# A change to a kernel

A Trainium2 kernel in raw Bass. Each change is traced through the code before it is run; then its result is given, and at the end why.

## The inputs

From the reference program:

~~~python
kernel_name = 'mk_adaln_d2_jaxref_r8_abd6d9'
~~~

The reference program's inputs, by name, type and shape:

~~~text
L0_attn_x: float32 [1, 1024, 256]
L0_attn_Wq: float32 [2048, 256]
L0_attn_Wk: float32 [512, 256]
L0_attn_Wv: float32 [512, 256]
L0_attn_Wo: float32 [256, 2048]
L0_attn_q_scale: float32 [128]
L0_attn_k_scale: float32 [128]
L0_ffn_w_gate: float32 [256, 64]
L0_ffn_w_shared_up: float32 [256, 128]
L0_ffn_w_shared_down: float32 [64, 256]
L0_ffn_w_up: float32 [64, 256, 64]
L0_ffn_w_down: float32 [64, 32, 256]
L0_c: float32 [1, 256]
L0_wmod: float32 [256, 1536]
L1_attn_log_A_diag: float32 [128]
L1_attn_B_mat: float32 [128, 256]
L1_attn_C_mat: float32 [256, 128]
L1_attn_D_vec: float32 [256]
L1_attn_ln_w: float32 [256]
L1_attn_ln_b: float32 [256]
L1_ffn_gate_weight: float32 [8, 256]
L1_ffn_gate_up_proj: float32 [8, 1024, 256]
L1_ffn_down_proj: float32 [8, 256, 512]
L1_c: float32 [1, 256]
L1_wmod: float32 [256, 1536]
~~~

## The kernel

This version passes the check below. Parts that the changes do not touch are left out, as marked.

~~~python
import concourse.bass as bass
from concourse import mybir
from contextlib import ExitStack
F32 = mybir.dt.float32
F32R = mybir.dt.float32r
BF16 = mybir.dt.bfloat16
I32 = mybir.dt.int32
U32 = mybir.dt.uint32
ALU = mybir.AluOpType
ACT = mybir.ActivationFunctionType
AX = mybir.AxisListType
P = 128
T, D = 1024, 256
NT = T // P
KC = D // P
NG, HPG, HD = 4, 4, 128
# ... lines 17 to 34 left out
PHASES = 2 * NG
# ... lines 36 to 47 left out
NUNITS = 3
# ... lines 49 to 129 left out
def program(nc, x_d, w_attn_d, w_out_d, qk_scale_d, gate0_d, ffn0_d, c_d, wmod_d, const_d,
            ssm_vec_d, bmat_d, cmat_d, lnwb_d, gate1_d, gate_up_d, down1_d, out_d, wt0_d, rows1_d, pairs1_d):
    ctx = ExitStack()
    def sem(name):
        return ctx.enter_context(nc.semaphore(name))
    def keep(name, shape, dt=F32):
        return ctx.enter_context(nc.sbuf_tensor(name, shape, dt))
    with ctx:
        x = keep("x", [P, NT, D])
        ident = keep("ident", [P, P])
        mask_b = keep("mask_b", [P, P], BF16)
        ident_b = keep("ident_b", [P, P], BF16)
        before_b = keep("before_b", [P, P], BF16)
        ones_b = keep("ones_b", [P, P], BF16)
        iota = keep("iota", [P, P])
        iota128 = keep("iota128", [P, NB1])
        row_id = keep("row_id", [P, 1])
        modc = keep("modc", [P, 2, 8])
        opc = keep("opc", [P, 2, 8])
        csb = keep("csb", [P, 4, P])
        gates = keep("gates", [P, 4, D])
        one = keep("one", [P, 1])
        ccol = keep("ccol", [P, 4])
        cth = keep("cth", [P, 4])
        csil = keep("csil", [P, 4])
        qks = keep("qks", [P, 2])
# ... lines 156 to 161 stand in the diff
        def stage(*specs):
            with ExitStack() as s:
                return [s.enter_context(nc.sbuf_tensor(name, shape, dt)) for name, shape, dt in specs]
        (hT_hi, hT_lo) = stage(("hT_hi", [P, KC, T], F32R), ("hT_lo", [P, KC, T], F32R))
        (xg, xgT, hidT, yo) = stage(
            ("xg", [P, NXG, D], F32), ("xgT", [P, 2, KC, SLOTS1], F32), ("hidT", [P, 2, H1 // P, SLOTS1], F32),
            ("yo", [P, NYO, D], F32))
        keep("under_hT", [P, 2 * KC * T])
        first_layer = ExitStack()
        def weights(name, shape, dt=F32):
            return first_layer.enter_context(nc.sbuf_tensor(name, shape, dt))
        wqkv_hi = weights("wqkv_hi", [P, KC, QKV], F32R)
        wo_hi = weights("wo_hi", [P, HPG, D], F32R)
        (wqkv_raw,) = stage(("wqkv_raw", [P, KC, QKV], F32))
        (wqkv_lo,) = stage(("wqkv_lo", [P, KC, QKV], F32R))
        weights("under_wqkv", [P, KC, QKV])
        (wo_raw,) = stage(("wo_raw", [P, HPG, D], F32))
# ... lines 179 to 241 left out
        xn_of = [xn_a, xn_b, xn_b, xn_b]
        ps = ctx.enter_context(nc.psum_tensor("ps", [P, 8, 512], F32))
        (setup_loaded, x_loaded, consts_ready, c_tanh, c_ready, mod_done, mod_ready, vec_step, ln_normed,
# ... lines 245 to 248 left out
         wo_scaled, y_added, kv_projected, key_sums, keys_copied, q_sums, r_spread, r_copied, o_normed) = [sem(n) for n in (
            "setup_loaded x_loaded consts_ready c_tanh c_ready mod_done mod_ready vec_step ln_normed "
# ... lines 251 to 254 left out
            "wo_scaled y_added kv_projected key_sums keys_copied q_sums r_spread r_copied o_normed").split()]
        (gate_loaded, logits_done, logits_exp, shifted, sel_ready, counted, wc_ready,
         wc_transposed, wT_ready, wT_stored, w_ready, up_done, tanh_done, silu_done, gated, weighted,
         hid_hi_done, hid_lo_done, down_done, ssm_loaded, a_step, u_done, scanned, hc_done, z_ready,
         z_transposed, stored) = [sem(n) for n in (
            "gate_loaded logits_done logits_exp shifted sel_ready counted wc_ready "
            "wc_transposed wT_ready wT_stored w_ready up_done tanh_done silu_done gated weighted "
            "hid_hi_done hid_lo_done down_done ssm_loaded a_step u_done scanned hc_done z_ready "
            "z_transposed stored").split()]
        w_raw_in = [sem(f"w_raw_in{b}") for b in range(NB)]
        wbc_in = [sem(f"wbc_in{b}") for b in range(NB)]
        w_high = sem("w_high")
        xg_in = [sem(f"xg_in{b}") for b in range(NXG)]
        yo_out = [sem(f"yo_out{b}") for b in range(NYO)]
        y_in = [sem(f"y_in{b}") for b in range(4)]
        (w1_loaded, rows_stored, chosen_ready, counted1, map_ready, mapped, slots_ready, owners_ready, xg_transposed,
         xgT_ready, gate_done, value_done, tanh1_done, fa1_done, hid1_done, hid_transposed, hidT_ready, expert_done,
         y_ready, y_summed) = [sem(n) for n in (
            "w1_loaded rows_stored chosen_ready counted1 map_ready mapped slots_ready owners_ready xg_transposed "
# ... lines 274 to 279 stand in the diff
        mod1_loaded = sem("mod1_loaded")
        mod_copied = sem("mod_copied")
        banks_marked = sem("banks_marked")
        x_in_sum = sem("x_in_sum")
        x_kept = sem("x_kept")
        gates1_ready = sem("gates1_ready")
        x_shifted = sem("x_shifted")
        x_out = sem("x_out")
        FF = [dict(total=1 + IT0, base=0, wused=(0,) * NB, cused=(-1,) + (0,) * (NB - 1), reuse=NB)]
        def walk(eng, f, body, start=0):
            for pos in range(start, FF[f]["total"]):
                body(pos, pos // NB, pos)
        block = ctx.enter_context(nc.Block())
        @block.sync
        def _(sp):
            sp.dma_start(ccol[:], c_d).then_inc(setup_loaded, 16)
            sp.dma_start(const[:], const_d).then_inc(setup_loaded, 16)
            sp.dma_start(wmod[:, :, 0:2 * D], wmod_d[:, 0, :, 0:2 * D]).then_inc(first_mod_loaded, 16)
            sp.dma_start(qks[:], qk_scale_d).then_inc(setup_loaded, 16)
            sp.dma_start(wqkv_raw[:], w_attn_d[0]).then_inc(wqkv_raw_in, 16)
            sp.dma_start(wmod[:, :, 2 * D:], wmod_d[:, 0, :, 2 * D:]).then_inc(rest_mod_loaded, 16)
            sp.dma_start(wo_raw[:], w_out_d[0]).then_inc(wo_raw_in, 16)
            for g in range(NG):
                if g < NG - 1:
                    sp.wait_ge(projected, g * NT + NT)
                    sp.dma_start(wqkv_raw[:], w_attn_d[g + 1]).then_inc(wqkv_raw_in, 16)
                if g > 0:
                    sp.wait_ge(wo_done, g * 4)
                    sp.dma_start(wo_raw[:], w_out_d[g]).then_inc(wo_raw_in, 16)
            def load_weights(f, src, pos, low):
                if low >= FF[f]["reuse"]:
                    sp.wait_ge(w_ready, pos + (FF[f]["base"] - NB + 1))
                sp.dma_start(w_raw[:, low % NB, :], src[pos]).then_inc(w_raw_in[low % NB], 16)
            def load_combine(f, row, pos, low):
                if low >= FF[f]["reuse"]:
                    sp.wait_ge(weighted, pos * 2 + 2 * (FF[f]["base"] - NB + 1))
                sp.dma_start(wbc[:, low % NB, :], row).then_inc(wbc_in[low % NB], 16)
            sp.wait_ge(y_added, 4 * NG)
            sp.dma_start(wgate[:], gate0_d).then_inc(gate_loaded, 16)
            for pos in range(NB):
                load_weights(0, ffn0_d, pos, pos)
            for kc in range(KC):
                sp.dma_start(wmod1[kc], wmod_d[:, 1, kc, :]).then_inc(mod1_loaded, 16)
            sp.dma_start(svec[:], ssm_vec_d).then_inc(ssm_loaded, 16)
            sp.dma_start(bT[:], bmat_d).then_inc(ssm_loaded, 16)
            sp.dma_start(cT[:], cmat_d).then_inc(ssm_loaded, 16)
            sp.dma_start(lnwb[:], lnwb_d.unsqueeze(0).to_broadcast([P, 2, D])).then_inc(ssm_loaded, 16)
            sp.dma_start(wgate1[:], gate1_d).then_inc(ssm_loaded, 16)
            sp.dma_start(wdn[:], down1_d).then_inc(w1_loaded, 16)
            sp.wait_ge(wT_ready, 1)
            sp.dma_start(wt0_d, wT[0:E0, :]).then_inc(wT_stored, 16)
            sp.wait_ge(wT_stored, 16)
            rows0 = wt0_d.rearrange("(i e) t -> i e t", e=EPT0)
            def tile0(pos, turn, low):
                if low >= NB:
                    load_weights(0, ffn0_d, pos, low)
                load_combine(0, rows0[pos - 1].unsqueeze(1).to_broadcast([EPT0, H0, T]), pos, low)
            walk(sp, 0, tile0, start=1)
            sp.wait_ge(down_done, 2 * (1 + IT0))
            for e in range(E1):
# ... lines 340 to 346 stand in the diff
            pairs1 = pairs1_d.rearrange("(k t p) d -> k p t d", k=TOPK1, p=P)
            for hf in range(2):
                for k in range(TOPK1):
                    sp.dma_start(y_pair[k][:, 4 * hf:4 * hf + 4, :],
                                 pairs1[k, :, 4 * hf:4 * hf + 4, :]).then_inc(y_in[2 * hf + k], 16)
            out_rows = out_d.rearrange("(t p) d -> p t d", p=P)
            for hf in range(2):
                sp.wait_ge(x_out, hf + 1)
                sp.dma_start(out_rows[:, 4 * hf:4 * hf + 4, :], x[:, 4 * hf:4 * hf + 4, :]).then_inc(stored, 16)
            sp.wait_ge(stored, 32)
        @block.gpsimd
        def _(pool):
            nc.gpsimd.memset(one[:], 1.0).then_inc(one_ready, 1)
            pool.wait_ge(one_ready, 1)
            def split(raw, hi, lo, raw_in, value, high, high_value, ready):
                pool.wait_ge(raw_in, value)
                nc.gpsimd.tensor_tensor(hi, raw, one[:].to_broadcast(list(raw.shape)) if len(raw.shape) == 2 else
                                        one[:].unsqueeze(2).to_broadcast(list(raw.shape)),
                                        ALU.mult).then_inc(high, 1)
                pool.wait_ge(high, high_value)
                nc.gpsimd.tensor_tensor(lo, raw, hi, ALU.subtract).then_inc(ready, 1)
            def outputs_low(m):
                pool.wait_ge(oT_hi_done, m + 1)
                nc.gpsimd.tensor_tensor(oT_lo[:, m % HPG, :], o_f[:], oT_hi[:, m % HPG, :],
                                        ALU.subtract).then_inc(oT_lo_done, 1)
            def normalise_keys(half):
                pool.wait_ge(keys_copied, 4 * half + 4)
                pool.wait_ge(qk_norm_step, half * NORM_STEPS + NORM_STEPS - 1)
                nc.gpsimd.tensor_tensor(k_f[:], k_f[:], rs_y[:, 16:20].unsqueeze(2).to_broadcast([P, 4, HD]),
                                        ALU.mult).then_inc(k_normed, 1)
            def output_weights(g):
                pool.wait_ge(wo_raw_in, 16 * g + 16)
                nc.gpsimd.tensor_tensor(wo_raw[:], wo_raw[:], gates[:, 0:1, :].to_broadcast([P, HPG, D]),
                                        ALU.mult).then_inc(wo_scaled, 1)
# ... lines 381 to 387 stand in the diff
                for m in range(2 * HPG * g - 2, 2 * HPG * g):
                    if m >= 0:
                        outputs_low(m)
                normalise_keys(2 * g + 1)
                outputs_low(2 * HPG * g)
                if g < NG - 1:
                    split(wqkv_raw[:], wqkv_hi[:], wqkv_lo[:], wqkv_raw_in, 16 * g + 32, wqkv_high, g + 2, wqkv_ready)
                outputs_low(2 * HPG * g + 1)
                output_weights(g)
                for m in range(2 * HPG * g + 2, 2 * HPG * g + 5):
                    outputs_low(m)
                if g < NG - 1:
                    normalise_keys(2 * g + 2)
                outputs_low(2 * HPG * g + 5)
            outputs_low(HEADS - 2)
            outputs_low(HEADS - 1)
            def ffn_weights(f):
                base, wused = FF[f]["base"], FF[f]["wused"]
                def tile(pos, turn, low):
                    b = low % NB
                    if low >= FF[f]["reuse"]:
                        pool.wait_ge(down_done, pos * 2 + 2 * (base - NB + 1))
                    pool.wait_ge(w_raw_in[b], turn * 16 + 16 * (wused[b] + 1))
                    down_rows = w_raw[:, b, 4 * P:]
                    nc.gpsimd.tensor_tensor(down_rows, down_rows, gates[:, 2 * f + 1, :],
                                            ALU.mult).then_inc(w_scaled, 1)
                    pool.wait_ge(w_scaled, pos + (base + 1))
                    pool.wait_ge(w_high, pos + 1)
# ... lines 416 to 422 stand in the diff
            nc.gpsimd.tensor_tensor(x_b[:], x[:], lnwb[:, 1:2, :].to_broadcast([P, NT, D]),
                                    ALU.add).then_inc(x_shifted, 1)
            pool.wait_ge(slots_ready, 1)
            pool.wait_ge(rows_stored, 32)
            ahead = NXG - 1
            for b in range(NB1 + ahead):
                if b < NB1:
                    if b >= NXG:
                        pool.wait_ge(xg_transposed, b - NXG + 1)
                    nc.gpsimd.indirect_dma_start(
                        out=xg[:, b % NXG, :], out_offset=None, in_=rows1_d,
                        in_offset=bass.IndirectOffsetOnAxis(ap=token_i[:, b:b + 1], axis=0)
                    ).then_inc(xg_in[b % NXG], 16)
                if b >= ahead:
                    d = b - ahead
                    pool.wait_ge(y_ready, d + 1)
                    nc.gpsimd.indirect_dma_start(
                        out=pairs1_d, out_offset=bass.IndirectOffsetOnAxis(ap=pair_i[:, d:d + 1], axis=0),
                        in_=yo[:, d % NYO, :], in_offset=None, bounds_check=TOPK1 * T - 1, oob_is_err=False
                    ).then_inc(yo_out[d % NYO], 16)
        @block.scalar
        def _(act):
            act.dma_start(x[:], x_d.rearrange("(t p) d -> p t d", p=P)).then_inc(x_loaded, 16)
            act.wait_ge(setup_loaded, 48)
            nc.scalar.activation(cth[:], ccol[:], ACT.Tanh, scale=0.5).then_inc(c_tanh, 1)
            nc.scalar.activation(ident[:], const[:, 0:P], ACT.Copy)
            nc.scalar.activation(ident_b[:], const[:, 0:P], ACT.Copy)
            nc.scalar.activation(mask_b[:], const[:, P:2 * P], ACT.Copy)
            nc.scalar.activation(before_b[:], const[:, 2 * P:3 * P], ACT.Copy)
# ... lines 452 to 457 stand in the diff
                    act.wait_ge(mod_ready, 1)
                for hf in range(2):
                    for kc in range(KC):
                        b = 2 * hf + kc
                        act.wait_ge(ln_transposed, 4 * n + b + 1)
                        cols = hT[:, kc, hf * 512:hf * 512 + 512]
                        nc.scalar.activation(cols, ps[:, 4 + b, :], ACT.Identity,
                                             bias=modc[:, layer, col + kc:col + kc + 1],
                                             scale=opc[:, layer, col + 2 + kc:col + 3 + kc]
                                             ).then_inc(h_full, 1)
                        if n >= 2:
                            continue
                        act.wait_ge(h_full, 4 * n + b + 1)
                        nc.scalar.activation(hT_hi[:, kc, hf * 512:hf * 512 + 512], cols,
# ... lines 472 to 477 stand in the diff
                m, g, c, h, qi = step_of(k)
                unit = UNIT_BASE[m] + u
                act.wait_ge(p_transposed, index + 1)
                if unit >= NUNITS:
                    act.wait_ge(pv_done, UNIT_FREE[unit - NUNITS])
                nc.scalar.activation(pT_hi[:, unit % NUNITS, 0:nb, qi * P:(qi + 1) * P],
                                     ps[:, ROTATING[place % 3], 0:nb * P].rearrange("p (j t) -> p j t", j=nb),
                                     ACT.Copy).then_inc(pT_hi_done, 1)
            def softmax_step(n):
                m, g, c, h, qi = step_of(n)
                w = blocks(n) * P
                pair = 2 * (n % 2)
                act.wait_ge(bias_ready, n + 1)
                if n >= 3:
                    act.wait_ge(p_transposed, STEP_TRANSPOSED[n - 3])
                nc.scalar.activation(prob[:, n % 3, 0:w],
                                     ps[:, pair:pair + 2, :].rearrange("p b k -> p (b k)")[:, 0:w], ACT.Exp,
                                     bias=negb[:, n % 2:n % 2 + 1], scale=rqs[:, 4 * c + qi, h:h + 1],
# ... lines 496 to 510 left out
            def queries_high(j, bank):
                act.wait_ge(q_transposed, j + 1)
                t = j % NT
                nc.scalar.activation(qT_hi[:, :, t * P:(t + 1) * P],
                                     ps[:, bank, :].rearrange("p (h t) -> p h t", h=HPG),
                                     ACT.Copy, scale=qks[:, 0:1]).then_inc(qT_hi_done, 1)
            def keys_high(half, bank):
                act.wait_ge(k_transposed, half + 1)
                nc.scalar.activation(kT_hi[:, half % 3, :], ps[:, bank, :], ACT.Copy,
                                     scale=qks[:, 1:2]).then_inc(kT_hi_done, 1)
# ... lines 521 to 552 left out
            def ffn(f):
# ... lines 554 to 559 left out
                def half_tanh(pos, low, hf):
# ... lines 561 to 563 left out
                    nc.scalar.activation(th[:, hf, :], ps[:, 4 + 2 * hf, :], ACT.Tanh,
                                         scale=0.5).then_inc(tanh_done, 1)
                weights_high(1)
                half_tanh(0, 0, 0)
                half_tanh(0, 0, 1)
                act.wait_ge(banks_marked, 2 * f + 1)
                for b in (0, 3):
                    nc.scalar.activation(ps[:, b, :], x[:, 2 * b:2 * b + 2, :].rearrange("p r d -> p (r d)"),
                                         ACT.Copy).then_inc(x_in_sum, 1)
                high(0, 0, 0, 0)
                def tile(pos, turn, low):
                    if pos + 1 < total:
                        weights_high(pos + 1)
                    for hf in range(2):
                        half_tanh(pos, low, hf)
                        if hf == 1:
                            high(pos, low, 0, 0)
                        elif low > 0:
                            high(pos, low, 1, 1)
# ... lines 583 to 598 stand in the diff
            def tokens_in(b):
                act.wait_ge(xg_transposed, b + 1)
                if b >= 2:
                    act.wait_ge(value_done, b - 1)
                for kc in range(KC):
                    nc.scalar.activation(xgT[:, b % 2, kc, :], ps[:, 0, kc * P:(kc + 1) * P], ACT.Identity,
                                         bias=modc[:, 1, 4 + kc:5 + kc],
                                         scale=opc[:, 1, 6 + kc:7 + kc]).then_inc(xgT_ready, 1)
            def hidden_in(b):
                act.wait_ge(hid_transposed, b + 1)
                if b >= 2:
                    act.wait_ge(expert_done, b - 1)
                nc.scalar.activation(hidT[:, b % 2, :, :].rearrange("p c s -> p (c s)"), ps[:, 1, :],
                                     ACT.Copy).then_inc(hidT_ready, 1)
            tokens_in(0)
            for b in range(NB1 + 1):
                if b < NB1:
# ... lines 616 to 618 left out
                    nc.scalar.activation(th1[:, b % 2, :], ps[:, 4 + b % 2, :], ACT.Tanh,
                                         scale=0.5).then_inc(tanh1_done, 1)
# ... lines 621 to 625 left out
        def _(dve):
# ... lines 627 to 631 left out
            def inverse_root(width, link_, first=0):
                s = slice(first, first + width)
                v, y, t = rs_in[:, s], rs_y[:, s], rs_t[:, s]
                link_(nc.vector.tensor_scalar(y.bitcast(I32), v.bitcast(I32), -0.5, RSQRT_SEED, ALU.mult, ALU.add))
                for _ in range(NEWTON):
                    link_(nc.vector.tensor_tensor(t, y, y, ALU.mult))
                    link_(nc.vector.scalar_tensor_tensor(t, t, -0.5, v, ALU.mult, ALU.mult))
                    link_(nc.vector.scalar_tensor_tensor(y, t, 1.5, y, ALU.add, ALU.mult))
            def idle_step():
                nc.vector.memset(idle[:], 0.0)
            def row_stats(src, tiles, link_, ready=lambda t: None, before=lambda: None):
                for t in tiles:
                    ready(t)
                    ins = nc.vector.bn_stats(stat[:, t, :], src(t))
                link_(ins)
                before()
                for t in tiles:
                    ins = nc.vector.bn_aggr(mv[:, t, :], stat[:, t, :])
                link_(ins)
# ... lines 651 to 656 stand in the diff
                                            ALU.subtract, ALU.mult).then_inc(ln_normed, 1)
            def signed_gates(rows, sign, size, layer):
                link(nc.vector.tensor_scalar(sign, rows, 0.0, 2.0, ALU.is_ge, ALU.mult))
                link(nc.vector.tensor_scalar(sign, sign, -1.0, None, ALU.add))
                link(nc.vector.scalar_tensor_tensor(size, rows, -1.0, rows, ALU.mult, ALU.max))
                link(nc.vector.scalar_tensor_tensor(gates[:, 2 * layer:2 * layer + 2, :], size, 0.25, sign,
                                                    ALU.max, ALU.mult))
            def split_input(n):
                hT = hT_of[n]
                for hf in range(2):
                    for kc in range(KC):
                        dve.wait_ge(h_hi, 4 * min(n, 2) + 2 * hf + kc + 1)
                        s = slice(hf * 512, hf * 512 + 512)
                        nc.vector.tensor_tensor(hT_lo[:, kc, s], hT[:, kc, s], hT_hi[:, kc, s],
                                                ALU.subtract).then_inc(h_lo, 1)
            dve.wait_ge(setup_loaded, 48)
            nc.vector.memset(ones_b[:], 1.0)
            dve.wait_ge(c_tanh, 1)
            link(nc.vector.scalar_tensor_tensor(csil[:], cth[:], 1.0, ccol[:], ALU.add, ALU.mult))
            link(nc.vector.tensor_scalar(csil[:], csil[:], 0.5, None, ALU.mult))
# ... lines 677 to 683 stand in the diff
            split_input(0)
            dve.wait_ge(mod_done, 2)
            nc.vector.tensor_copy(modc[:, 0, 4:8], ps[:, 2, 0:4])
            nc.vector.tensor_scalar(opc[:, 0, 4:8], ps[:, 2, 0:4], 1.0, None, ALU.add)
            nc.vector.tensor_copy(grow[:], ps[:, 1, :].rearrange("p (r d) -> p r d", r=2)).then_inc(mod_copied, 1)
            dve.wait_ge(mod_copied, 1)
            signed_gates(grow[:], gsgn[:], gmag[:], 0)
            norm_steps = [0]
            def norm_link(ins):
                norm_steps[0] += 1
                ins.then_inc(qk_norm_step, 1)
                dve.wait_ge(qk_norm_step, norm_steps[0])
            def norm_part(half, part):
                v, y, t = rs_in[:, 0:20], rs_y[:, 0:20], rs_t[:, 0:20]
                if part == 0:
                    dve.wait_ge(key_sums, 4 * half + 4)
                    dve.wait_ge(square_sums, 4 * half + 4)
# ... lines 701 to 707 left out
                else:
                    t0 = 4 * (half % 2)
                    norm_link(nc.vector.tensor_scalar(rqs[:, t0:t0 + 4, :].rearrange("p t h -> p (t h)"),
                                                      rs_y[:, 0:16], HD ** -0.5, None, ALU.mult))
# ... lines 712 to 724 left out
            def probs_low(index, detail, place):
# ... lines 726 to 729 left out
                dst = (slice(None), unit % NUNITS, slice(0, nb), slice(qi * P, (qi + 1) * P))
                nc.vector.tensor_tensor(pT_lo[dst],
                                        ps[:, ROTATING[place % 3], 0:nb * P].rearrange("p (j t) -> p j t", j=nb),
                                        pT_hi[dst], ALU.subtract).then_inc(pT_lo_done, 1)
# ... lines 734 to 754 left out
            def add_output(y, bank):
                dve.wait_ge(wo_done, y + 1)
                t0 = 2 * (y % 4)
                nc.vector.tensor_tensor(x[:, t0:t0 + 2, :], x[:, t0:t0 + 2, :],
                                        ps[:, bank, :].rearrange("p (r d) -> p r d", r=2), ALU.add).then_inc(y_added, 1)
            for n in range(FIRST, LAST):
# ... lines 761 to 776 left out
                        dve.wait_ge(r_spread, m - 1)
                    nc.vector.reciprocal(rinv[:, m % 2, :], rsum[:, m % 2, :]).then_inc(row_inv, 1)
                for kind, index, detail, place in BANK_AT[n]:
                    bank = ROTATING[place % 3]
                    if kind == "kv":
                        keys_values(index, bank)
                    elif kind == "q":
                        query_sums(index)
                    elif kind == "qt":
                        queries_low(index, bank)
                    elif kind == "kt":
                        keys_low(index, bank)
                    elif kind == "y":
                        add_output(index, bank)
                chain = norm_part_at(n)
                if chain is not None:
                    norm_part(*chain)
# ... lines 794 to 799 stand in the diff
                                      ).then_inc(wT_ready, 1)
            def ffn(f, width):
                base, total, cused = FF[f]["base"], FF[f]["total"], FF[f]["cused"]
                def low_half(pos, hf, back):
                    dve.wait_ge(hid_hi_done, pos * 2 + (2 * (base - back) + hf + 1))
                    nc.vector.tensor_tensor(hid_lo[:, hf, :], fc[:, hf, :], hid_hi[:, hf, :],
                                            ALU.subtract).then_inc(hid_lo_done, 1)
                def gate_half(pos, hf):
                    k1 = 2 * base + hf + 1
                    dve.wait_ge(tanh_done, pos * 2 + k1)
                    nc.vector.scalar_tensor_tensor(fa[:, hf, :], th[:, hf, :], 1.0, ps[:, 4 + 2 * hf, :],
                                                   ALU.add, ALU.mult).then_inc(silu_done, 1)
                    dve.wait_ge(silu_done, pos * 2 + k1)
                    nc.vector.tensor_tensor(fb[:, hf, :], fa[:, hf, :], ps[:, 5 + 2 * hf, :],
                                            ALU.mult).then_inc(gated, 1)
                def tile(pos, turn, low, gated_before=False):
                    buf = low % NB
# ... lines 817 to 825 left out
                                                    ALU.mult).then_inc(weighted, 1)
                        else:
                            dve.wait_ge(wbc_in[buf], turn * 16 + 16 * (cused[buf] + 1))
                            nc.vector.tensor_tensor(fc[:, hf, :], fb[:, hf, :],
                                                    wbc[:, buf, hf * 512:hf * 512 + 512],
                                                    ALU.mult).then_inc(weighted, 1)
                        if hf == 1:
                            low_half(pos, 0, 0)
                        elif low > 0:
                            low_half(pos, 1, 1)
                gate_half(0, 0)
                store_combine(f, width)
                gate_half(0, 1)
                dve.wait_ge(banks_marked, 2 * f + 2)
                nc.vector.tensor_copy(ps[:, 1:3, :], x[:, 2:6, :].rearrange("p (b r) d -> p b (r d)", b=2)
                                      ).then_inc(x_in_sum, 1)
                tile(0, 0, 0, gated_before=True)
# ... lines 843 to 849 stand in the diff
            dve.wait_ge(logits_exp, 1)
            link(nc.vector.tensor_copy(key[:], ps[:, 0, :].rearrange("p (t e) -> p t e", t=NT)))
            for t in range(NT):
                ins = nc.vector.max(top[:, t, :], key[:, t, :])
            link(ins)
            for t in range(NT):
                ins = nc.vector.max_index(topi[:, t, :], top[:, t, :], key[:, t, :])
            link(ins)
            last = top[:, :, TOPK0 - 1:TOPK0].to_broadcast([P, NT, E0])
            nc.vector.tensor_copy(topf[:], topi[:]).then_inc(vec_step, 1)
            steps[0] += 1
            nc.vector.tensor_tensor(eq[:], key[:], last, ALU.is_gt)
            nc.vector.tensor_tensor(wc[:], key[:], last, ALU.is_ge)
            dve.wait_ge(vec_step, steps[0])
            link(nc.vector.tensor_tensor(sel[:], iota[:, 0:E0].unsqueeze(1).to_broadcast([P, NT, E0]),
                                         topf[:, :, TOPK0 - 1:TOPK0].to_broadcast([P, NT, E0]), ALU.is_le))
            link(nc.vector.tensor_tensor(sel[:], sel[:], eq[:], ALU.max))
# ... lines 867 to 874 left out
            link(nc.vector.tensor_tensor(ws[:], ws[:], rsm[:, 2, :].unsqueeze(2).to_broadcast([P, NT, E0]),
                                         ALU.mult))
            dve.wait_ge(mod_done, 3)
            nc.vector.tensor_copy(modc[:, 1, :], ps[:, 1, 0:8])
            nc.vector.tensor_scalar(opc[:, 1, :], ps[:, 1, 0:8], 1.0, None, ALU.add)
            link(nc.vector.tensor_copy(key[:].rearrange("p t e -> p (t e)"), ps[:, 2, :]))
            dve.wait_ge(counted, 1)
            nc.vector.scalar_tensor_tensor(wc[:], ps[:, 3, :].rearrange("p (t e) -> p t e", t=NT), float(CAP),
                                           ws[:], ALU.is_lt, ALU.mult).then_inc(wc_ready, 1)
            ffn(0, E0)
            def gate_rows(t):
                return t[:].rearrange("p t e -> p (t e)").rearrange("p (r d) -> p r d", r=2)
            dve.wait_ge(ssm_loaded, 80)
            signed_gates(gate_rows(key), gate_rows(eq), gate_rows(ws), 1)
            nc.vector.tensor_scalar(opd[:], svec[:, 1:1 + KC], 1.0, None, ALU.add).then_inc(gates1_ready, 1)
            nc.vector.tensor_tensor(lnwb[:], lnwb[:], gates[:, 2:3, :].to_broadcast([P, 2, D]),
                                    ALU.mult).then_inc(gates1_ready, 1)
# ... lines 892 to 898 stand in the diff
            dve.wait_ge(a_step, 2)
            for hf in range(2):
                dve.wait_ge(u_done, hf + 1)
                nc.vector.tensor_tensor_scan(hs[:, hf * 512:hf * 512 + 512], a_disc[:].to_broadcast([P, 512]),
                                             ps[:, hf, :], 0.0 if hf == 0 else hs[:, 511:512], ALU.mult,
                                             ALU.add).then_inc(scanned, 1)
                dve.wait_ge(scanned, hf + 1)
            for hf in range(2):
                for mc in range(KC):
                    b = 2 * hf + mc
                    dve.wait_ge(hc_done, b + 1)
                    s = slice(hf * 512, hf * 512 + 512)
                    nc.vector.scalar_tensor_tensor(zT[:, mc, s], hT_b[:, mc, s], opd[:, mc:mc + 1], ps[:, 4 + b, :],
                                                   ALU.mult, ALU.add).then_inc(z_ready, 1)
            row_stats(lambda t: sums[:, t, :], range(NT), link, lambda t: dve.wait_ge(z_transposed, 2 * (t // 2) + 2))
            for t in range(NT):
                ins = nc.vector.scalar_tensor_tensor(xn_b[:, t, :], sums[:, t, :], mv[:, t, 0:1], lnwb[:, 0, :],
                                                     ALU.subtract, ALU.mult)
            link(ins)
            dve.wait_ge(x_shifted, 1)
            for t in range(NT):
                ins = nc.vector.scalar_tensor_tensor(x[:, t, :], xn_b[:, t, :], rs_y[:, t:t + 1], x_b[:, t, :],
# ... lines 921 to 927 stand in the diff
            nc.vector.tensor_tensor(sig[:, :, 0:E1], lg, rsm[:, 0, :].unsqueeze(2).to_broadcast([P, NT, E1]),
                                    ALU.subtract).then_inc(shifted, 1)
            dve.wait_ge(logits_exp, 2)
            link(nc.vector.reduce_sum(rsm[:, 1, :], key[:, :, 0:E1], AX.X))
            link(nc.vector.reciprocal(rsm[:, 1, :], rsm[:, 1, :]))
            link(nc.vector.tensor_tensor(key[:, :, 0:E1], key[:, :, 0:E1],
                                         rsm[:, 1, :].unsqueeze(2).to_broadcast([P, NT, E1]), ALU.mult))
            for t in range(NT):
                ins = nc.vector.max(top[:, t, :], key[:, t, 0:E1])
            link(ins)
            for t in range(NT):
                ins = nc.vector.max_index(topi[:, t, :], top[:, t, :], key[:, t, 0:E1])
            link(ins)
            link(nc.vector.tensor_copy(topf[:], topi[:]))
            experts = iota[:, 0:E1].unsqueeze(1).to_broadcast([P, NT, E1])
            for k in range(TOPK1):
                ins = nc.vector.tensor_tensor(chosen[:, k * NT:(k + 1) * NT, :], experts,
# ... lines 945 to 1009 left out
                if b > 0:
                    expert_out(b - 1)
            expert_out(NB1 - 1)
            for hf in range(2):
                for k in range(TOPK1):
                    dve.wait_ge(y_in[2 * hf + k], 16)
                    if k:
                        dve.wait_ge(y_summed, hf + 1)
                    for t in range(4 * hf, 4 * hf + 4):
                        ins = nc.vector.scalar_tensor_tensor(x[:, t, :], y_pair[k][:, t, :], wpair[:, k, t:t + 1],
                                                             x[:, t, :], ALU.mult, ALU.add)
                    ins.then_inc(x_out if k else y_summed, 1)
        @block.tensor
        def _(pe):
            def three(out, w_hi_, w_lo_, m_hi, m_lo, start, stop):
                nc.tensor.matmul(out, w_hi_, m_hi, start=start, stop=False, skip_group_check=True)
                nc.tensor.matmul(out, w_hi_, m_lo, start=False, stop=False, skip_group_check=True)
                return nc.tensor.matmul(out, w_lo_, m_hi, start=False, stop=stop, skip_group_check=True)
# ... lines 1028 to 1034 stand in the diff
                                                      xn[:, 4 * hf + t, kc * P:(kc + 1) * P], ident[:])
                        ins.then_inc(ln_transposed, 1)
            def mod_columns(w, layer, bank, col, kinds):
                for i, kind in enumerate(kinds):
                    for mc in range(KC):
                        j = col + KC * i + mc
                        for kc in range(KC):
                            ins = nc.tensor.matmul(ps[:, bank, j:j + 1],
                                                   w[kc][:, kind * D + mc * P:kind * D + (mc + 1) * P],
                                                   csil[:, 2 * layer + kc:2 * layer + kc + 1],
                                                   start=(kc == 0), stop=(kc == KC - 1), skip_group_check=True)
                return ins
            def gate_rows(w, layer, bank):
                for i, kind in enumerate((2, 5)):
                    for kc in range(KC):
                        ins = nc.tensor.matmul(ps[:, bank, i * D:(i + 1) * D], csb[:, 2 * layer + kc, :],
                                               w[kc][:, kind * D:(kind + 1) * D],
# ... lines 1052 to 1064 left out
            def bank_free(place):
# ... lines 1066 to 1072 left out
                elif kind == "y":
                    pe.wait_ge(y_added, index + 1)
# ... lines 1075 to 1082 left out
            def project(out, t, cols):
                tok = slice(t * P, (t + 1) * P)
# ... lines 1085 to 1088 left out
            def scores(n):
# ... lines 1090 to 1092 left out
                q = slice((4 * c + qi) * P, (4 * c + qi + 1) * P)
# ... lines 1094 to 1126 left out
            def output_rows(y, bank):
                g, p = y // 4, y // 2
                pe.wait_ge(wo_ready, g + 1)
                for h in range(HPG):
                    pe.wait_ge(oT_lo_done, HPG * p + h + 1)
                    for t in range(2):
                        tok = slice((2 * (y % 2) + t) * P, (2 * (y % 2) + t + 1) * P)
# ... lines 1134 to 1137 left out
            for n in range(FIRST, LAST):
# ... lines 1139 to 1147 left out
                for kind, index, detail, place in BANK_AT[n]:
                    bank = ROTATING[place % 3]
                    if kind == "kv":
# ... lines 1151 to 1153 left out
                        project(ps[:, bank, 0:2 * HD], index % NT, slice(HPG * HD, QKV)).then_inc(kv_projected, 1)
                    elif kind == "q":
                        bank_free(place)
                        project(ps[:, bank, :], index % NT, slice(0, HPG * HD)).then_inc(projected, 1)
# ... lines 1158 to 1203 left out
            def ffn(f, combine):
                base, total = FF[f]["base"], FF[f]["total"]
                def up(pos, low, hf):
# ... lines 1207 to 1209 left out
                    tok = slice(hf * 512, hf * 512 + 512)
                    for v in range(2):
                        for kc in range(KC):
                            s = slice((2 * kc + v) * P, (2 * kc + v + 1) * P)
# ... lines 1214 to 1216 left out
                def down(pos, buf, hf, back):
                    pe.wait_ge(hid_lo_done, pos * 2 + (2 * (base - back) + hf + 1))
                    for t in range(4):
                        tile = 4 * hf + t
                        tok = slice(t * P, (t + 1) * P)
# ... lines 1222 to 1351 left out
def kernel(L0_attn_x, L0_attn_Wq, L0_attn_Wk, L0_attn_Wv, L0_attn_Wo, L0_attn_q_scale, L0_attn_k_scale,
# ... lines 1353 to 1363 left out
    for g in range(NG):
        rows = slice(g * HPG * HD, (g + 1) * HPG * HD)
        kv = slice(g * HD, (g + 1) * HD)
# ... lines 1367 to 1409 left out
~~~

## The check

Each version is built for the chip and then run in the instruction-level simulator with its race detector on. The run must end, and the outputs must be finite and agree with the reference within bounds. A version can fail by a data race, a semaphore race, a deadlock, NaN or inf, wrong values, a read of memory that it has not written, or a refusal by the build. The simulator fills memory that was never written with NaN and refuses most reads of bytes that still belong to an earlier tile.

## Change 1, to the kernel above

~~~diff
--- before.py
+++ after.py
@@ -156,6 +156,7 @@
         stat = keep("stat", [P, NT, 6])
         mv = keep("mv", [P, NT, 2])
         idle = keep("idle", [P, 1])
+        shift = keep("shift", [P, NT])
         rs_in = keep("rs_in", [P, NT * 5])
         rs_y = keep("rs_y", [P, NT * 5])
         rs_t = keep("rs_t", [P, NT * 5])
@@ -274,6 +275,8 @@
             "xgT_ready gate_done value_done tanh1_done fa1_done hid1_done hid_transposed hidT_ready expert_done "
             "y_ready y_summed").split()]
         w_scaled = sem("w_scaled")
+        shift_ready = sem("shift_ready")
+        rows_normed = sem("rows_normed")
         one_ready = sem("one_ready")
         first_mod_loaded = sem("first_mod_loaded")
         rest_mod_loaded = sem("rest_mod_loaded")
@@ -340,7 +343,7 @@
                 sp.dma_start(wgu[:, e, :], gate_up_d[:, e, :]).then_inc(w1_loaded, 16)
             rows1 = rows1_d.rearrange("(t p) d -> p t d", p=P)
             for hf in range(2):
-                sp.wait_ge(ln_normed, 3 * NT + 4 * hf + 4)
+                sp.wait_ge(rows_normed if hf else ln_normed, 16)
                 sp.dma_start(rows1[:, 4 * hf:4 * hf + 4, :], xn_b[:, 4 * hf:4 * hf + 4, :]).then_inc(rows_stored, 16)
             for b in range(NYO):
                 sp.wait_ge(yo_out[b], 16 * len(range(b, NB1, NYO)))
@@ -381,7 +384,7 @@
                 pool.wait_ge(wo_scaled, g + 1)
                 split(wo_raw[:], wo_hi[:], wo_lo[:], wo_raw_in, 16 * g + 16, wo_high, g + 1, wo_ready)
             pool.wait_ge(wqkv_high, 1)
-            pool.wait_ge(ln_normed, NT)
+            pool.wait_ge(ln_normed, 4)
             nc.gpsimd.tensor_tensor(wqkv_lo[:], wqkv_raw[:], wqkv_hi[:], ALU.subtract).then_inc(wqkv_ready, 1)
             normalise_keys(0)
             for g in range(NG):
@@ -416,7 +419,7 @@
                     nc.gpsimd.tensor_tensor(w_lo[:, b, :], w_raw[:, b, :], w_hi[:, b, :],
                                             ALU.subtract).then_inc(w_ready, 1)
                 walk(pool, f, tile)
-            pool.wait_ge(ln_normed, 2 * NT)
+            pool.wait_ge(ln_normed, 8)
             ffn_weights(0)
             pool.wait_ge(gates1_ready, 2)
             pool.wait_ge(x_kept, 2)
@@ -452,6 +455,11 @@
             nc.scalar.activation(iota128[:], const[:, 3 * P:3 * P + NB1], ACT.Copy, scale=float(SLOTS1))
             nc.scalar.activation(row_id[:], const[:, 4 * P:4 * P + 1], ACT.Copy)
             nc.scalar.activation(iota[:], const[:, 3 * P:4 * P], ACT.Copy).then_inc(consts_ready, 1)
+            def normalise_rows(n, src, dst, tiles):
+                act.wait_ge(shift_ready, n + 1)
+                for t in tiles:
+                    nc.scalar.activation(dst[:, t, :], src(t), ACT.Identity, bias=shift[:, t:t + 1],
+                                         scale=rs_y[:, t:t + 1]).then_inc(rows_normed, 1)
             def modulate(n, layer, col):
                 hT = hT_of[n]
                 if n == 0:
@@ -472,6 +480,7 @@
                                              ACT.Copy).then_inc(h_hi, 1)
             act.wait_ge(wqkv_raw_in, 16)
             nc.scalar.activation(wqkv_hi[:], wqkv_raw[:], ACT.Copy).then_inc(wqkv_high, 1)
+            normalise_rows(0, lambda t: x[:, t, :], xn_of[0], range(4, NT))
             modulate(0, 0, 0)
             def probs_high(index, detail, place):
                 k, u, j0, nb = detail
@@ -583,16 +592,21 @@
                 walk(act, f, tile, start=1)
                 high(total - 1, total - 1, 1, 0)
             weights_high(0)
+            act.wait_ge(y_added, 4 * NG)
+            normalise_rows(1, lambda t: x[:, t, :], xn_of[1], range(4))
             modulate(1, 0, 4)
             act.wait_ge(logits_done, 1)
             nc.scalar.activation(sig[:], ps[:, 0, :].rearrange("p (t e) -> p t e", t=NT), ACT.Exp,
                                  scale=-1.0).then_inc(logits_exp, 1)
             ffn(0)
+            sums = ps[:, 0:4, :].rearrange("p b (r d) -> p (b r) d", r=2)
+            normalise_rows(2, lambda t: sums[:, t, :], xn_of[2], range(4, NT))
             modulate(2, 1, 0)
             act.wait_ge(ssm_loaded, 80)
             nc.scalar.activation(a_t[:], svec[:, 0:1], ACT.Exp).then_inc(a_step, 1)
             act.wait_ge(a_step, 1)
             nc.scalar.activation(a_disc[:], a_t[:], ACT.Exp, scale=-1.0).then_inc(a_step, 1)
+            normalise_rows(3, lambda t: x[:, t, :], xn_of[3], range(4, NT))
             modulate(3, 1, 4)
             act.wait_ge(shifted, 1)
             nc.scalar.activation(key[:, :, 0:E1], sig[:, :, 0:E1], ACT.Exp).then_inc(logits_exp, 1)
@@ -651,6 +665,10 @@
                 s = slice(tiles[0], tiles[-1] + 1)
                 link_(nc.vector.tensor_scalar(rs_in[:, s], mv[:, s, 1], EPS_LN, None, ALU.add))
                 inverse_root(len(tiles), link_, tiles[0])
+            def shifts(tiles):
+                s = slice(tiles[0], tiles[-1] + 1)
+                nc.vector.scalar_tensor_tensor(shift[:, s], mv[:, s, 0], -1.0, rs_y[:, s], ALU.mult,
+                                               ALU.mult).then_inc(shift_ready, 1)
             def normalise(src, dst, tiles):
                 for t in tiles:
                     nc.vector.tensor_scalar(dst[:, t, :], src(t), mv[:, t, 0:1], rs_y[:, t:t + 1],
@@ -677,7 +695,8 @@
             nc.vector.tensor_copy(csb[:], csil[:].unsqueeze(2).to_broadcast([P, 4, P])).then_inc(c_ready, 1)
             dve.wait_ge(x_loaded, 16)
             row_stats(lambda t: x[:, t, :], range(NT), link)
-            normalise(lambda t: x[:, t, :], xn_of[0], range(NT))
+            shifts(range(4, NT))
+            normalise(lambda t: x[:, t, :], xn_of[0], range(4))
             dve.wait_ge(mod_done, 1)
             nc.vector.tensor_copy(modc[:, 0, 0:4], ps[:, 0, 0:4])
             nc.vector.tensor_scalar(opc[:, 0, 0:4], ps[:, 0, 0:4], 1.0, None, ALU.add).then_inc(mod_ready, 1)
@@ -794,6 +813,7 @@
                 if n == STEPS + 1:
                     dve.wait_ge(y_added, 4 * NG - 2)
                     row_stats(lambda t: x[:, t, :], range(4), link)
+                    shifts(range(4))
             def store_combine(f, width):
                 dve.wait_ge(wc_transposed, f + 1)
                 nc.vector.tensor_copy(wT[0:width, :], ps[0:width, 1:3, :].rearrange("p b t -> p (b t)")
@@ -843,7 +863,6 @@
                 walk(dve, f, tile, start=1)
                 low_half(total - 1, 1, 0)
             dve.wait_ge(y_added, 4 * NG)
-            normalise(lambda t: x[:, t, :], xn_of[1], range(4))
             row_stats(lambda t: x[:, t, :], range(4, NT), link)
             normalise(lambda t: x[:, t, :], xn_of[1], range(4, NT))
             split_input(1)
@@ -892,7 +911,8 @@
             sums = ps[:, 0:4, :].rearrange("p b (r d) -> p (b r) d", r=2)
             row_stats(lambda t: sums[:, t, :], range(NT), link,
                       lambda t: dve.wait_ge(down_done, 2 * (1 + IT0) - 1 + t // 4))
-            normalise(lambda t: sums[:, t, :], xn_of[2], range(NT))
+            shifts(range(4, NT))
+            normalise(lambda t: sums[:, t, :], xn_of[2], range(4))
             for hf in range(2):
                 nc.vector.tensor_copy(x[:, 4 * hf:4 * hf + 4, :], sums[:, 4 * hf:4 * hf + 4, :]).then_inc(x_kept, 1)
             dve.wait_ge(gates1_ready, 2)
@@ -921,7 +941,8 @@
                                                      ALU.mult, ALU.add)
             link(ins)
             row_stats(lambda t: x[:, t, :], range(NT), link)
-            normalise(lambda t: x[:, t, :], xn_of[3], range(NT))
+            shifts(range(4, NT))
+            normalise(lambda t: x[:, t, :], xn_of[3], range(4))
             dve.wait_ge(logits_done, 2)
             lg = ps[:, 0, 0:NT * E1].rearrange("p (t e) -> p t e", t=NT)
             link(nc.vector.reduce_max(rsm[:, 0, :], lg, AX.X))
@@ -1028,7 +1049,7 @@
             def transpose_input(n):
                 xn = xn_of[n]
                 for hf in range(2):
-                    pe.wait_ge(ln_normed, NT * n + 4 * hf + 4)
+                    pe.wait_ge(ln_normed if (hf == 1) == (n == 1) else rows_normed, 4 * n + 4)
                     for kc in range(KC):
                         for t in range(4):
                             ins = nc.tensor.transpose(ps[:, 4 + 2 * hf + kc, t * P:(t + 1) * P],
~~~

### Trace

1. The diff, hunk by hunk.
 - New SBUF `shift` [P, NT], F32, 32 bytes per partition.
 - New semaphores `shift_ready` and `rows_normed`.
 - SP stores `rows1` on `ln_normed`/`rows_normed` >= 16 instead of `3 * NT + 4 * hf + 4`.
 - Pool waits go from `ln_normed` NT and 2*NT to 4 and 8.
 - ACT gains `normalise_rows`, reading `shift`, `rs_y` and a source, and writing half of `xn_of[n]`. It is called for n=0 (tiles 4-7 of x), n=1 (tiles 0-3 of x, after a `y_added` wait), n=2 (tiles 4-7 of PSUM `sums`, banks 2-3) and n=3 (tiles 4-7 of x).
 - DVE gains `shifts` and loses the matching half of each `normalise`.
 - PE `transpose_input` picks its semaphore by n and hf.

2. Arithmetic. The old form is (x - mean) * rs. The new one is `ACT.Identity` with `scale=rs_y[:, t:t+1]` and `bias=shift`, where shift = mean * -1.0 * rs. ACTIVATE computes func(scale*in + bias), so the two agree to fp32 rounding. `modulate` already uses Identity with two [P,1] pointer operands, so the operand form is legal. A PSUM source is legal for ACT.

3. Counts.
 - DVE increments `ln_normed` four times per n: n=0 tiles 0-3, n=1 tiles 4-7, n=2 and n=3 tiles 0-3. The totals are 4, 8, 12, 16.
 - ACT increments `rows_normed` likewise: 4, 8, 12, 16.
 - `shift_ready` reaches 1, 2, 3, 4, one per n, and ACT waits n + 1.
 - Each of the three semaphores has a single incrementing engine, so no wait can be met by a foreign increment.

4. The PE selector `(hf == 1) == (n == 1)`.
 - n=0, hf=0: False == False, so `ln_normed` >= 4, which is tiles 0-3 by DVE.
 - n=0, hf=1: True == False, so `rows_normed` >= 4, tiles 4-7 by ACT.
 - n=1, hf=0: False == True, so `rows_normed` >= 8, tiles 0-3 by ACT.
 - n=1, hf=1: `ln_normed` >= 8, tiles 4-7 by DVE.
 - n=2 and n=3 follow n=0 with 12 and 16.
 Every half waits on its own writer. SP's `rows_normed if hf else ln_normed`, 16, matches n=3 as well.

5. Is `rs_y` complete when ACT reads it? `inverse_root` passes each step through `link_`, and `shifts` itself reads `rs_y` before incrementing `shift_ready`. The Newton writes therefore precede the increment, and the increment rides on the instruction that writes `shift`.

6. Can DVE overwrite `rs_y[:, 4:8]` for n=0 while ACT still reads it? `norm_part` reuses columns 0:20. Before it, `split_input(0)` waits up to `h_hi` 4. That follows `h_full`, which follows `ln_transposed` for hf=1, which follows PE's wait on `rows_normed` >= 4. Those waits order ACT's reads ahead of the reuse.

7. For n=1, ACT reads `rs_y[:, 0:4]` and `shift[:, 0:4]`, while DVE's next `row_stats(range(4, NT))` writes columns 4:8 only. The following full-width `row_stats` sits behind `down_done`. The same DVE queue has passed `split_input(1)`, which waits for both halves and thus for `rows_normed` 8.

8. For n=2, the z norm rewrites `rs_y` 0:8. DVE first waits `u_done` 2 and `hc_done`, and reads `hT_b`. The lines producing `u_done` are left out, but hf=1 of hT exists only after PE's `rows_normed` >= 12. The z norm also writes all of `xn_b`; the transposes that read ACT's half stand ahead of that same hT.

9. Destinations and sources. For n=1, ACT has waited `y_added` 16, which DVE also waits for before its own `xn_b` writes. So any attention buffer under `xn_b` is as finished for ACT as for DVE (the layout is left out). For n=2, `shift_ready` 3 follows DVE's `down_done` waits, which covers the PSUM accumulation in banks 2-3 and the earlier transposes from `xn_b`. For n=3, `shift_ready` 4 follows DVE's writes to x and its reads of `xn_b` as a temporary.

10. The Pool waits are weakened for ACT's half: `ln_normed` 8 no longer means that rows 0-3 of n=1 are written. What did the wait guard? The printed `ffn_weights(0)` right behind it handles `w_raw`, `w_hi`, `w_lo` and `gates`, none of which ACT's rows read. Even the old count did not cover PE's transposes reading `xn_b`, so it could not have guarded `xn_b` against a reuse. At the first wait, `wqkv_lo` lies over `wqkv_raw`, whose ACT reader is covered by `wqkv_high` 1.

11. Deadlock?
 - ACT n=0 waits on DVE stats that need only `x_loaded` and the setup steps.
 - ACT n=1 comes after `weights_high(0)` and needs `y_added` 16 and the shift at `n == STEPS + 1`. The printed DVE gate there is `4 * NG - 2`, so y=12 and y=13, the last adds to tiles 0-3, are in.
 - ACT n=2 needs `down_done`, for which ACT's last `high` is already issued.
 - ACT n=3 comes after both `a_step` increments that the scan needs.
 No cycle appears.

12. Shared PSUM at n=2. ACT reads `sums[:, 4:8]` in banks 2-3. After normalising tiles 0-3, DVE runs `tensor_copy(x[:, 4 * hf:4 * hf + 4, :], sums[...])`; its hf=1 trip reads banks 2-3 too. Does a line order the two? Between `shifts` and that copy DVE has no wait on `rows_normed`, so none does. Both are reads, so no value changes in memory. The Trainium skill's PSUM page says ScalarE and VectorE reading one bank and quadrant together do collide on silicon, so this is a genuine exposure.

13. How close do they come? By the VectorE page's cycle figures, DVE first does four 256-element PSUM reads (about 0.39 us each) and a 1024-element copy of banks 0-1 (about 1.2 us), near 2.75 us in all. Four ACT activations with two pointer operands, by the ScalarE page, take about 2.0 us from the same start. The overlap is avoided by timing only; a detector treating unordered reads of one bank as a conflict would object.

14. Later writers of banks 2-3: z transposes refill `sums`, and they descend from hT of n=2, hence from `rows_normed` 12. ACT's reads are ordered ahead of any such write.

15. Weighing. Counts, selectors and reuse of `rs_y`, `shift` and `xn_b` close on printed waits. The riskiest new access is ACT's read of banks 2-3 beside DVE's `x_kept` copy. No line orders the pair, but both only read and the estimated times keep them apart. PE's `4 * n + 4` wait on `rows_normed` closes the write hazard there. The forecast is a pass, with a PSUM bank conflict as the main alternative.

Verdict before the run: it passes the check (chance of passing: 62 in 100).

### Result

The version failed with a data race.

~~~text
PsumBankConflict: PSUM bank conflict (core 0): Activation READ(ps) and the earlier DVE READ(ps) both use PSUM bank 2, partitions 0-31, and nothing orders them: the earlier instruction is DVE instruction #1068 and engine Activation is only synchronized with DVE instructions through #1062.
Prior Instruction I-4962 : DVE TensorCopy out=[dt.float32@x_set+1024:[[2048, 128], [1, 1024]]] in=[dt.float32@ps_set+1024:[[4096, 128], [1, 1024]]]  update:S[x_kept]++1
Current Instruction I-2361 : ACT Activation wait:S[shift_ready]>=3 out=[dt.float32@xn_b_set+1024:[[2048, 128], [1, 256]]] in=[dt.float32@ps_set+1024:[[4096, 128], [1, 256]], dt.float32@shift_set+4:[[8, 128], [1, 1]], dt.float32@rs_y_set+4:[[40, 128], [1, 1]], 0] func=ActivationFunctionType.Identity  update:S[rows_normed]++1
~~~

## Trying a fix

Steps 12 and 13 found this fault. DVE instruction #1068 is the `hf` = 1 `x_kept` copy of bank 2; the n=2 ACT activation is synchronized only through #1062. Estimated times order nothing; the copy needs ACT's twelfth `rows_normed` first.

~~~diff
--- before.py
+++ after.py
@@ -915,4 +915,6 @@
             normalise(lambda t: sums[:, t, :], xn_of[2], range(4))
             for hf in range(2):
+                if hf:
+                    dve.wait_ge(rows_normed, 12)
                 nc.vector.tensor_copy(x[:, 4 * hf:4 * hf + 4, :], sums[:, 4 * hf:4 * hf + 4, :]).then_inc(x_kept, 1)
             dve.wait_ge(gates1_ready, 2)
~~~

ACT reaches 12 only after its four n=2 reads of banks 2-3, so the second copy follows them; the first copy touches banks 0-1 alone. `shift_ready` 3 is issued before the wait and ACT's rows need nothing later from DVE, so no cycle arises. Increments 13 to 16 need `shift_ready` 4, behind this wait. The remaining risk is a hidden conflict at n=3 or in left-out lines; a pass is likely. Chance of passing: 88 in 100.

The patched version passed the check.

The pass confirms that `dve.wait_ge(rows_normed, 12)` cures the conflict without a deadlock; the patched version was not run on a chip. The cause's "copy of bank 2" is short: 1024 elements from `ps_set+1024` cover banks 2 and 3, so all four ACT tiles have to be counted. DVE's second copy can no longer overlap ACT's reads, and Pool's `x_kept` >= 2 comes after them. ScalarE keeps its half.

## Why change 1 failed

The rule is stated by both the message and the Trainium skill's PSUM page: two engines on one bank and quadrant must be ordered, reads against reads included. In the kernel before the change both readers of `sums` were on DVE, so no two engines met there.

On a chip (not run), an overlap raises `PSUM_COLLISION` and mostly returns wrong data. Whether these two overlap depends on timing.

The trace in hindsight. Step 12 found the exact pair and asked the right question: "Does a line order the two?", answered "none does". It then softened this with "Both are reads, so no value changes in memory", although its next sentence says that such reads collide and calls the pair a genuine exposure; the PSUM page adds that colliding readers mostly get wrong data.

Step 13 replaced an order by durations, about 2.75 us for DVE against 2.0 us for ACT. That assumes ACT starts as soon as `shift_ready` reaches 3, but the wait is only a lower bound on its start. The step even noted that a detector might object, and step 15 still forecast a pass, although the check fails any version with a data race. The missing wait decided the case before the run.

The counts of steps 3 and 4 hold on recount, and the patched version relies on them: 12 is the `rows_normed` total after n=2.

To carry over. When part of a PSUM read moves from VectorE to ScalarE, list every remaining VectorE access to the same banks and quadrants, reads included, and check that semaphore waits order each of them before or after ScalarE's reads. An estimate that one finishes earlier is not an order.
